# A change to a kernel

A Trainium2 kernel in raw Bass. Each change is traced through the code before it is run; then its result is given, and at the end why.

## The inputs

From the reference program:

~~~python
kernel_name = 'mk_xattn_seq_d1_seqx_r4_64a91f'
~~~

The reference program's inputs, by name, type and shape:

~~~text
x: float32 [16, 112, 320]
ctx_2048: float32 [16, 375, 512]
fside_S_0: float32 [112]
L0_xattn_W_q: float32 [320, 320]
L0_xattn_W_k: float32 [512, 320]
L0_xattn_W_v: float32 [512, 320]
L0_xattn_W_k_ip: float32 [512, 320]
L0_xattn_W_v_ip: float32 [512, 320]
L0_xattn_W_out: float32 [320, 320]
L0_xattn_b_out: float32 [320]
~~~

## The kernel

This version passes the check below. Parts that the changes do not touch are left out, as marked.

~~~python
import concourse.bass as bass
from concourse import mybir
from concourse.alu_op_type import AluOpType as ALU
from contextlib import ExitStack
F32 = mybir.dt.float32
F16 = mybir.dt.float16
ACT = mybir.ActivationFunctionType
AX = mybir.AxisListType
B, S, C = 16, 112, 320
T, E = 375, 512
NIP = 4
TX = T - NIP
H = 20
DH = C // H
P = 128
EC = E // P
CC = (C + P - 1) // P
CR = C - (CC - 1) * P
TC = T // 3
NT = 3
TROWS = [min(TC, TX - i * TC) for i in range(NT)]
NG = C // 32
HH = H // 2
VW = DH + 1 + NIP
OW = HH * 2 * VW
HALF_W = OW + HH * NIP
EPS = 1e-12
SEM_SCALE = 0.5
W_UP = 64.0
G_DOWN = 1.0 / 64.0
Q_SCALE = DH ** -0.5
NM = 10
PIECE_Q, PIECES_K, PIECES_G, PIECES_V = 0, (1, 2, 3), (4, 5, 6), (7, 8, 9)
PIECE_TURN_G = PIECES_V[0]
MAKE_STEP = {2 * k: k for k in range(NM)}
NX = 4
PIECES_TEXT, PIECE_X = (0, 1, 2), 3
TURN_STEP = {1: 0, 3: 1, 5: 2, 7: 3}
NF = 4
FINISH_STEP = {13: 0, 15: 1, 17: 2, 18: 3}
VALS_STEP, POW_STEPS, EXP_STEP = 0, (3, 4, 5, 6), 9
SOFT_AT = {(2, 0): 0, (2, 1): 1, (2, 2): 2, (3, 0): 3,
           (7, 0): 4, (7, 1): 5, (7, 2): 6, (8, 0): 7, (8, 1): 8, (8, 2): 9,
           (10, 0): 10, (10, 1): 11, (10, 2): 12, (11, 0): 13}
SOFT_LATER = 2
SOFT = len(SOFT_AT)
SOFT_NORMS, SOFT_ARGS = 4, 10
TEXT_OUT_STEP = 8
K_IP_STEP, RESIDUAL_STEP = 1, 19
POW_HEADS = H // len(POW_STEPS)
SP_ = P
TP = 3 * P
def channels(j):
    return P if j < CC - 1 else CR
class Batch:
    def __init__(self, n, odd, pair):
        self.n, self.odd, self.pair = n, odd, pair
    def next(self):
        return Batch(self.n + 1, 1 - self.odd, self.pair + self.odd)
    def last(self):
        return Batch(self.n - 1, 1 - self.odd, self.pair - (1 - self.odd))
def build(nc, x, ctx, mask, w_q, w_k, w_v, w_k_ip, w_v_ip, w_out, b_out, out):
    scratch = nc.dram_tensor("v_ip_scratch", (B * NIP, C), F32, kind="Internal").ap()
    stack = ExitStack()
    with stack:
        def sb(name, shape, dt=F32):
            return stack.enter_context(nc.sbuf_tensor(name, shape, dt))
        def ps(name, shape):
            return stack.enter_context(nc.psum_tensor(name, shape, F32))
        def sem(name):
            return stack.enter_context(nc.semaphore(name))
# ... lines 72 to 104 left out
        x_lo = sb("x_lo", [P, CC, S], F16)
        k_hi = sb("k_hi", [P, CC, T], F16)
        k_lo = sb("k_lo", [P, CC, T], F16)
        q_hi = sb("q_hi", [P, CC, 2, SP_], F16)
        q_lo = sb("q_lo", [P, CC, 2, SP_], F16)
        k_st = [sb(f"k_st{i}", [P, NG, T], F16) for i in range(2)]
        q_st = [sb(f"q_st{i}", [P, NG, 2, SP_], F16) for i in range(2)]
        gram_hi = [sb(f"gram_hi{i}", [TC, NT, TX], F16) for i in range(2)]
        gram_lo = [sb(f"gram_lo{i}", [TC, NT, TX], F16) for i in range(2)]
        gram_2hi = sb("gram_2hi", [TC, 2, TX], F16)
        val = [sb(f"val{i}", [TC, NT, H, 2 * VW], F16) for i in range(2)]
        low = sb("low", [S, 4])
        prob = sb("prob", [S, 4, T])
        pT_hi = sb("pT_hi", [TC, 2, NT, SP_], F16)
        pT_lo = sb("pT_lo", [TC, 2, NT, SP_], F16)
        prob_16 = sb("prob_16", [S, 2, TX], F16)
        dual = sb("dual", [S, 2, TX])
        quad_junk = sb("quad_junk", [S, 2, TX])
        quad = [sb(f"quad{i}", [S, H]) for i in range(2)]
        half_sb = [sb(f"half_sb{i}", [S, 2, HALF_W]) for i in range(2)]
        vals = sb("vals", [S, H, VW])
        rsum = sb("rsum", [S, H])
        nrm = sb("nrm", [S, 4, H])
        fused = sb("fused", [S, H, NIP])
        fmax = sb("fmax", [S, 3, H])
        fexp = sb("fexp", [S, H, NIP])
        fprob = sb("fprob", [S, H, NIP])
        fprob_T = sb("fprob_T", [H * NIP, S])
        text_out = sb("text_out", [S, C])
        attn = sb("attn", [S, CC * P])
        attn_hi = sb("attn_hi", [P, CC, S], F16)
        attn_lo = sb("attn_lo", [P, CC, S], F16)
        out_sb = sb("out_sb", [S, C])
        ps_score = [ps(f"ps_score{i}", [P, 512]) for i in range(2)]
        ps_pT = ps("ps_pT", [P, 512])
        ps_gram = [ps(f"ps_gram{i}", [P, 512]) for i in range(2)]
        ps_val = ps("ps_val", [P, 512])
        ps_prep = ps("ps_prep", [P, 512])
        ps_light = ps("ps_light", [P, 512])
        s_w = [sem(f"s_w{i}") for i in range(4)]
        s_wq, s_wo, s_ip = sem("s_wq"), sem("s_wo"), sem("s_ip")
        s_small = sem("s_small")
        s_ctx, s_x = sem("s_ctx"), [sem(f"s_x{i}") for i in range(2)]
        s_ctx0 = [sem(f"s_ctx0_{i}") for i in range(NT)]
        s_vip_out, s_vip_in = sem("s_vip_out"), sem("s_vip_in")
        s_kst = [sem(f"s_kst{i}") for i in range(2)]
        s_qst = [sem(f"s_qst{i}") for i in range(2)]
        s_store = sem("s_store")
        s_zero, s_const, s_qmask, s_wsplit_hi, s_wsplit_lo = (sem(n) for n in ("s_zero", "s_const", "s_qmask", "s_wsplit_hi", "s_wsplit_lo"))
        s_pool_set, s_fill, s_ipsq, s_ipdiag = sem("s_pool_set"), sem("s_fill"), sem("s_ipsq"), sem("s_ipdiag")
        s_setup_pe, s_setup_ev = sem("s_setup_pe"), sem("s_setup_ev")
        s_prep, s_prep_hi, s_prep_lo = sem("s_prep"), sem("s_prep_hi"), sem("s_prep_lo")
        s_turn, s_turn_hi, s_turn_lo = sem("s_turn"), sem("s_turn_hi"), sem("s_turn_lo")
        s_xbias, s_kip = sem("s_xbias"), sem("s_kip")
        s_score, s_low, s_prob = sem("s_score"), sem("s_low"), sem("s_prob")
        s_pT, s_pT_hi, s_pT_lo = sem("s_pT"), sem("s_pT_hi"), sem("s_pT_lo")
        s_prob_16, s_dual = sem("s_prob_16"), sem("s_dual")
        s_gram, s_val, s_quad, s_half = sem("s_gram"), sem("s_val"), sem("s_quad"), sem("s_half")
        s_vals, s_chain, s_soft, s_rn = sem("s_vals"), sem("s_chain"), sem("s_soft"), sem("s_rn")
        s_fin_exp, s_attn_hi = sem("s_fin_exp"), sem("s_attn_hi")
        s_text_out, s_fin, s_fin_ev = sem("s_text_out"), sem("s_fin"), sem("s_fin_ev")
        SETUP_BANKS = (ps_prep, ps_gram[0], ps_gram[1])
        TURN_BANKS = (*ps_score, ps_pT, ps_light)
        block = stack.enter_context(nc.Block())
        def reached(eng, s, value):
            if not (isinstance(value, int) and value <= 0):
                eng.wait_ge(s, value)
        def all_batches(eng, body, tail):
            pairs = B // 2
            body(Batch(0, 0, 0), True, True, False)
            body(Batch(1, 1, 0), True, True, True)
            with eng.Fori(1, pairs - 1) as i:
                body(Batch(2 * i, 0, i), True, True, True)
                body(Batch(2 * i + 1, 1, i), True, True, True)
            body(Batch(B - 2, 0, pairs - 1), True, False, True)
            body(Batch(B - 1, 1, pairs - 1), False, False, True)
            tail(Batch(B, 0, pairs))
        def load_rows(eng, dst, src, s):
            eng.dma_start(dst[:, 0:CC - 1, 0:C], src[0:(CC - 1) * P, :].rearrange("(c p) n -> p c n", p=P)).then_inc(s, 16)
            eng.dma_start(dst[0:CR, CC - 1, 0:C], src[(CC - 1) * P:C, :]).then_inc(s, 16)
        def load_context_weight(eng, i):
            eng.dma_start(w_raw[:, :, i, :], (w_k, w_v, w_k_ip, w_v_ip)[i].rearrange("(c p) n -> p c n", p=P)).then_inc(s_w[i], 16)
        @block.sync
        def _(sp):
            def load_ctx(a):
                sp.wait_ge(s_turn, NX * (a.n - 1) + PIECES_TEXT[-1] + 1)
                sp.dma_start(ctx_sb[:, :, :], ctx[a.n, :, :].rearrange("(c p) e -> p c e", p=TC)).then_inc(s_ctx, 16)
            def load_x(a):
                reached(sp, s_turn, NX * (a.n - 2) + PIECE_X + 1)
                reached(sp, s_xbias, a.n - 1)
                sp.dma_start(x_sb[a.odd][:, 0:C], x[a.n, :, :]).then_inc(s_x[a.odd], 16)
            def restack(dst, srcs, s):
                for quad_ in range(4):
                    ng = len(range(quad_, NG, 4))
                    for term, src in enumerate(srcs):
                        sp.dma_start(dst[32 * term:32 * term + 32, quad_::4], src[32 * quad_:32 * quad_ + 32, 0:ng]).then_inc(s, 16)
            def stack_kq(a):
                reached(sp, s_score, H * (a.n - 1))
                sp.wait_ge(s_prep_lo, NM * a.n + PIECE_Q + 1)
                restack(q_st[a.odd], (q_hi, q_hi, q_lo, q_lo), s_qst[a.odd])
                sp.wait_ge(s_prep_lo, NM * a.n + PIECES_K[-1] + 1)
                sp.wait_ge(s_kip, a.n + 1)
                restack(k_st[a.odd], (k_hi, k_lo, k_hi, k_lo), s_kst[a.odd])
            def spread_v_ip():
                sp.wait_ge(s_setup_ev, 4)
                sp.dma_start(scratch[:, :], vip_rows[:, :]).then_inc(s_vip_out, 16)
                sp.wait_ge(s_vip_out, 16)
                sp.wait_ge(s_pool_set, 1)
                vip_view = scratch.rearrange("(n b) c -> n b c", n=NIP)
                for h in range(H):
                    sp.dma_start(vip_diag[h * NIP:(h + 1) * NIP, :, h * DH:(h + 1) * DH],
                                 vip_view[:, :, h * DH:(h + 1) * DH]).then_inc(s_vip_in, 16)
            for c in range(NT):
                sp.dma_start(ctx_sb[:, c, :], ctx[0, c * TC:(c + 1) * TC, :]).then_inc(s_ctx0[c], 16)
            sp.wait_ge(s_zero, 1)
            load_x(Batch(0, 0, 0))
            for n in range(NIP):
                sp.dma_start(ip_rows[n * B:(n + 1) * B, :], ctx[:, TX + n, :]).then_inc(s_ip, 16)
            load_context_weight(sp, 2)
            load_context_weight(sp, 1)
            load_x(Batch(1, 1, 0))
            load_ctx(Batch(1, 1, 0))
            load_context_weight(sp, 3)
            sp.dma_start(bias_sb[:, :], b_out.partition_broadcast(S)).then_inc(s_small, 16)
            sp.dma_start(mask_sb[:, :], mask.rearrange("(s a) -> s a", a=1)).then_inc(s_small, 16)
            sp.wait_ge(s_const, 3)
            stack_kq(Batch(0, 0, 0))
            load_rows(sp, wo_sb, w_out, s_wo)
            def body(b, prepare, turning, finishing):
                if turning:
                    load_ctx(b.next().next())
                    load_x(b.next().next())
                if isinstance(b.n, int) and b.n == 0:
                    spread_v_ip()
                if prepare:
                    stack_kq(b.next())
            all_batches(sp, body, lambda b: None)
        @block.gpsimd
        def _(pool):
            for x_ in x_sb:
                nc.gpsimd.memset(x_[:, C:CC * P], 0.0)
            nc.gpsimd.memset(wq_sb[:, 0:CC - 1, C:CC * P], 0.0)
            for w_ in (wq_sb, wo_sb):
                last = nc.gpsimd.memset(w_[:, CC - 1, :], 0.0)
            last.then_inc(s_zero, 1)
            nc.gpsimd.memset(ident[:, :], 0.0)
            nc.gpsimd.memset(head_rows[:, :, :], 1.0).then_inc(s_fill, 1)
            pool.wait_ge(s_fill, 1)
            nc.gpsimd.affine_select(out=ident[:, :], in_=ident[:, :], compare_op=ALU.not_equal, fill=1.0,
                                    base=0, pattern=[[-1, P]], channel_multiplier=1).then_inc(s_const, 1)
            nc.gpsimd.affine_select(out=head_rows[:, :, :], in_=head_rows[:, :, :], compare_op=ALU.is_ge, fill=0.0,
                                    base=0, pattern=[[-DH, 2], [-2 * DH, 4]], channel_multiplier=1).then_inc(s_fill, 1)
            pool.wait_ge(s_fill, 2)
            nc.gpsimd.affine_select(out=head_rows[:, :, :], in_=head_rows[:, :, :], compare_op=ALU.is_ge, fill=0.0,
                                    base=DH - 1, pattern=[[DH, 2], [2 * DH, 4]], channel_multiplier=-1).then_inc(s_const, 1)
            for t_ in (*text_hi, *text_lo):
                nc.gpsimd.memset(t_[:, :, T:TP], 0.0)
            for t_ in (q_hi, q_lo, pT_hi, pT_lo):
                nc.gpsimd.memset(t_[:, :, :, S:SP_], 0.0)
            for t_ in (kip_hi, kip_lo):
                nc.gpsimd.memset(t_[:, CC - 1, :, :], 0.0)
            nc.gpsimd.memset(ident_16[:, :], 0.0).then_inc(s_fill, 1)
            pool.wait_ge(s_fill, 3)
            nc.gpsimd.affine_select(out=ident_16[:, :], in_=ident_16[:, :], compare_op=ALU.not_equal, fill=1.0,
                                    base=0, pattern=[[-1, P]], channel_multiplier=1).then_inc(s_const, 1)
            nc.gpsimd.memset(minus_half[:, :], -0.5)
            nc.gpsimd.memset(ones[:, :], 1.0)
            nc.gpsimd.memset(attn[:, C:CC * P], 0.0)
            nc.gpsimd.memset(prob[:, :, TX:T], 0.0)
            for v in val:
                nc.gpsimd.memset(v[:, :, :, DH:DH + 1], 1.0)
                nc.gpsimd.memset(v[:, :, :, VW + DH:VW + DH + 1], 0.0)
            nc.gpsimd.memset(vip_diag[:, :, :], 0.0).then_inc(s_pool_set, 1)
            def residual(a):
                pool.wait_ge(s_x[a.odd], 16 * (a.pair + 1))
                reached(pool, s_fin_ev, NF * (a.n - 1))
                nc.gpsimd.tensor_tensor(x_bias[a.odd][:, :], x_sb[a.odd][:, 0:C], bias_sb[:, :], ALU.add).then_inc(s_xbias, 1)
            def batch_k_ip(a):
                reached(pool, s_kst[1 - a.odd], 256 * (a.last().pair + 1))
                for k_, ip in ((k_hi, kip_hi), (k_lo, kip_lo)):
                    last = nc.gpsimd.tensor_copy(k_[:, :, TX:T], ip[:, :, :, bass.ds(a.n, 1)].rearrange("p c n a -> p c (n a)"))
                last.then_inc(s_kip, 1)
            pool.wait_ge(s_setup_ev, 3)
            batch_k_ip(Batch(0, 0, 0))
            pool.wait_ge(s_ipsq, 1)
            pool.wait_ge(s_pool_set, 1)
            nc.gpsimd.tensor_tensor(ip_norm[:, 2:3], ip_norm[:, 1:2], minus_half[0:B * NIP, 0:1], ALU.pow).then_inc(s_pool_set, 1)
            pool.wait_ge(s_small, 32)
            residual(Batch(0, 0, 0))
            def duals(b, h):
                g = H * b.n + h
                pool.wait_ge(s_prob_16, g + 1)
                reached(pool, s_quad, g - 1)
                nc.gpsimd.tensor_tensor(dual[:, h % 2, :], prob[:, h % 4, 0:TX], prob_16[:, h % 2, :], ALU.subtract).then_inc(s_dual, 1)
            def end(f, step):
                if step == VALS_STEP:
                    hs = half_sb[f.odd]
                    pool.wait_ge(s_half, 2 * f.n + 2)
                    reached(pool, s_text_out, f.n)
                    reached(pool, s_soft, SOFT * (f.n - 1) + SOFT_ARGS)
                    for half in range(2):
                        o = hs[:, half, 0:OW].rearrange("s (h w) -> s h w", w=2 * VW)
                        last = nc.gpsimd.tensor_tensor(vals[:, half * HH:(half + 1) * HH, :], o[:, :, 0:VW], o[:, :, VW:2 * VW], ALU.add)
                    last.then_inc(s_vals, 1)
                if step in POW_STEPS:
                    h0 = POW_STEPS.index(step) * POW_HEADS
                    pool.wait_ge(s_soft, SOFT * f.n + SOFT_NORMS)
                    nc.gpsimd.tensor_tensor(nrm[:, 3, h0:h0 + POW_HEADS], nrm[:, 2, h0:h0 + POW_HEADS],
                                            minus_half[0:S, 0:POW_HEADS], ALU.pow).then_inc(s_rn, 1)
                if step == TEXT_OUT_STEP:
                    pool.wait_ge(s_vals, f.n + 1)
                    reached(pool, s_fin_ev, NF * f.n)
                    nc.gpsimd.tensor_tensor(text_out[:, :].rearrange("s (h d) -> s h d", d=DH), vals[:, :, 0:DH],
                                            rsum[:, :].unsqueeze(2).to_broadcast([S, H, DH]), ALU.mult).then_inc(s_text_out, 1)
            duals(Batch(0, 0, 0), 0)
            def body(b, prepare, turning, finishing):
                for h in range(H):
                    if h + 1 < H:
                        duals(b, h + 1)
                    elif prepare:
                        duals(b.next(), 0)
                    if finishing:
                        end(b.last(), h)
                    if prepare and h == K_IP_STEP:
                        batch_k_ip(b.next())
                    if prepare and h == RESIDUAL_STEP:
                        residual(b.next())
            def tail(b):
                for step in range(TEXT_OUT_STEP + 1):
                    end(b.last(), step)
            all_batches(pool, body, tail)
        @block.tensor
        def _(pe):
            def split3(dst, parts_l, parts_r, chunks):
                n, total = 0, 3 * chunks
                for c in range(chunks):
                    for a, b_ in ((0, 0), (0, 1), (1, 0)):
                        last = nc.tensor.matmul(dst, parts_l(a, c), parts_r(b_, c), start=(n == 0), stop=(n == total - 1))
                        n += 1
                return last
            w = (w_hi, w_lo)
            def light_bank_free(turned, finished):
                reached(pe, s_turn_lo, turned)
                reached(pe, s_turn_hi, turned)
                reached(pe, s_fin_ev, finished)
            def turn(a, k, banks=(ps_light,)):
                bank = banks[k % len(banks)]
                if k in PIECES_TEXT:
                    i = k - PIECES_TEXT[0]
                    if isinstance(a.n, int) and a.n == 0:
                        pe.wait_ge(s_ctx0[i], 16)
                    elif i == 0:
                        pe.wait_ge(s_ctx, 16 * a.n)
                    for e in range(EC):
                        last = nc.tensor.transpose(bank[:, e * TC:(e + 1) * TC], ctx_sb[:, i, e * P:(e + 1) * P], ident[0:TC, 0:TC])
                else:
                    pe.wait_ge(s_x[a.odd], 16 * (a.pair + 1))
# ... lines 362 to 364 left out
            def make(a, k, banks=(ps_prep,)):
                bank = banks[k % len(banks)]
                text = (text_hi[a.odd], text_lo[a.odd])
                reached(pe, s_prep_lo, NM * a.n + k + 1 - len(banks))
                if k == PIECE_Q:
                    pe.wait_ge(s_turn_lo, NX * (a.n + 1))
                    pe.wait_ge(s_turn_hi, NX * (a.n + 1))
                if k == PIECES_K[0]:
                    pe.wait_ge(s_turn_lo, NX * a.n + PIECES_TEXT[-1] + 1)
                if k == PIECE_TURN_G:
                    pe.wait_ge(s_prep_hi, NM * a.n + PIECES_G[1] + 1)
                if k in PIECES_K:
                    j = k - PIECES_K[0]
                    m = channels(j)
                    last = split3(bank[0:m, 0:TX], lambda h_, e: w[h_][:, e, 0, j * P:j * P + m],
                                  lambda h_, e: text[h_][:, e, 0:TX], EC)
                elif k == PIECE_Q:
                    for j in range(CC):
                        last = split3(bank[:, j * S:(j + 1) * S], lambda h_, c: (wq_hi, wq_lo)[h_][0:channels(c), c, j * P:(j + 1) * P],
# ... lines 384 to 389 left out
                else:
                    i = k - PIECES_V[0]
                    m, n0 = TROWS[i], i * TC
                    if k == PIECE_TURN_G:
                        g, blocks = gram_hi[a.odd], bank[:, C:512].bitcast(F16)
                        for n, (i, j) in enumerate(((0, 1), (0, 2), (1, 2))):
                            nc.tensor.transpose(blocks[0:TROWS[j], n * P:n * P + TC], g[:, i, j * TC:j * TC + TROWS[j]], ident_16[0:TC, 0:TC])
                    last = split3(bank[:, 0:C], lambda h_, e: text[h_][:, e, n0:n0 + P],
                                  lambda h_, e: w[h_][:, e, 1, :], EC)
                last.then_inc(s_prep, 1)
            def scores(b, h):
                g = H * b.n + h
                if h == 0:
                    pe.wait_ge(s_kst[b.odd], 256 * (b.pair + 1))
                    pe.wait_ge(s_qst[b.odd], 256 * (b.pair + 1))
                reached(pe, s_prob, g - 1)
                nc.tensor.matmul(ps_score[h % 2][:, 0:TX], q_st[b.odd][:, h // 2, h % 2, :], k_st[b.odd][:, h // 2, 0:TX],
                                 start=True, stop=True).then_inc(s_score, 1)
            def transposes(b, h):
                g = H * b.n + h
                pe.wait_ge(s_prob, g + 1)
                reached(pe, s_pT_lo, g)
                for i in range(NT):
                    last = nc.tensor.transpose(ps_pT[0:TC, i * S:(i + 1) * S], prob[:, h % 4, i * TC:(i + 1) * TC],
                                               ident[0:S, 0:S])
                last.then_inc(s_pT, 1)
            def products(b, h):
                g = H * b.n + h
                if h == 0:
                    pe.wait_ge(s_prep_lo, NM * (b.n + 1))
                pe.wait_ge(s_pT_lo, g + 1)
                reached(pe, s_quad, g - 1)
# ... lines 422 to 424 left out
                def gram_part(i):
                    hi = pT_hi[0:TROWS[i], h % 2, i, :]
                    nc.tensor.matmul(ps_gram[h % 2][:, 0:TX], hi, gh[0:TROWS[i], i, :], start=(i == 0), stop=False, skip_group_check=True)
                    last = nc.tensor.matmul(ps_gram[h % 2][:, i * TC:TX], hi, gl[0:TROWS[i], i, i * TC:TX], start=False,
                                            stop=(i == NT - 1), skip_group_check=True)
                    if i == NT - 1:
                        last.then_inc(s_gram, 1)
                def val_part(i):
                    r = TROWS[i]
                    nc.tensor.matmul(ps_val[:, o:o + 2 * VW], pT_hi[0:r, h % 2, i, :], v[0:r, i, h, :], start=(i == 0), stop=False,
                                     skip_group_check=True)
                    nc.tensor.matmul(ps_val[:, o:o + VW], pT_lo[0:r, h % 2, i, :], v[0:r, i, h, 0:VW], start=False,
                                     stop=(i == NT - 1), skip_group_check=True)
# ... lines 438 to 443 left out
                else:
                    for i in range(NT):
                        gram_part(i)
                        val_part(i)
                nc.tensor.matmul(ps_val[:, OW + hh * NIP:OW + (hh + 1) * NIP], q_st[b.odd][:, h // 2, h % 2, :],
                                 k_st[b.odd][:, h // 2, TX:T], start=True, stop=True, skip_group_check=True).then_inc(s_val, 1)
            def finish(f, k):
                if k == 0:
# ... lines 452 to 464 left out
                last.then_inc(s_fin, 1)
            start, second = Batch(0, 0, 0), Batch(1, 1, 0)
            pe.wait_ge(s_const, 1)
            for k in range(NX):
                turn(start, k, TURN_BANKS)
# ... lines 470 to 473 left out
            pe.wait_ge(s_wsplit_lo, 1)
            make(start, PIECE_Q, SETUP_BANKS)
            pe.wait_ge(s_wsplit_lo, 2)
            for k in PIECES_K:
                make(start, k, SETUP_BANKS)
            pe.wait_ge(s_setup_ev, 1)
# ... lines 480 to 487 left out
            for k in range(NX):
                turn(second, k, TURN_BANKS)
            pe.wait_ge(s_const, 3)
            make(start, PIECES_G[0], SETUP_BANKS)
            for k in PIECES_G[1:]:
# ... lines 493 to 507 left out
            scores(start, 2)
            pe.wait_ge(s_prep_lo, NM)
            pe.wait_ge(s_setup_ev, 5)
            def body(b, prepare, turning, finishing):
                turned, finished = (NX * (b.n + 2) if turning else NX * B), (NF * (b.n - 1) if finishing else 0)
                for h in range(H):
                    if h + 3 < H:
                        scores(b, h + 3)
                    elif prepare:
                        scores(b.next(), h + 3 - H)
                    if h + 1 < H:
                        transposes(b, h + 1)
                    elif prepare:
                        transposes(b.next(), 0)
                    products(b, h)
                    if prepare and h in MAKE_STEP:
                        make(b.next(), MAKE_STEP[h])
                    if turning and h in TURN_STEP:
                        light_bank_free(turned, finished)
                        turn(b.next().next(), TURN_STEP[h])
                        turned = turned + 1
                    if finishing and h in FINISH_STEP:
                        light_bank_free(turned, finished)
                        finish(b.last(), FINISH_STEP[h])
                        finished = finished + 1
            def tail(b):
                for k in range(NF):
                    light_bank_free(NX * B, NF * (B - 1) + k)
                    finish(b.last(), k)
            all_batches(pe, body, tail)
        @block.scalar
        def _(act):
            def turn_hi(a, k, banks=(ps_light,)):
                bank = banks[k % len(banks)]
                act.wait_ge(s_turn, NX * a.n + k + 1)
                if k in PIECES_TEXT:
                    i = k - PIECES_TEXT[0]
                    last = nc.scalar.activation(text_hi[a.odd][:, :, i * TC:(i + 1) * TC],
                                                bank[:, 0:EC * TC].rearrange("p (e t) -> p e t", t=TC), ACT.Copy)
                else:
                    last = nc.scalar.activation(x_hi[:, :, :].rearrange("p c s -> p (c s)"), bank[:, 0:CC * S], ACT.Copy)
                last.then_inc(s_turn_hi, 1)
            def make_hi(a, k, banks=(ps_prep,)):
                bank = banks[k % len(banks)]
                act.wait_ge(s_prep, NM * a.n + k + 1)
                if k in PIECES_K:
                    j = k - PIECES_K[0]
                    if j == 0:
                        reached(act, s_kst[1 - a.odd], 256 * (a.last().pair + 1))
                    m = channels(j)
                    last = nc.scalar.activation(k_hi[0:m, j, 0:TX], bank[0:m, 0:TX], ACT.Copy, scale=1.0 / W_UP)
                elif k == PIECE_Q:
                    reached(act, s_qst[1 - a.odd], 256 * (a.last().pair + 1))
                    for e in range(2):
                        last = nc.scalar.activation(q_hi[:, :, e, 0:S], bank[:, 0:CC * S].rearrange("p (c s) -> p c s", s=S),
                                                    ACT.Copy, scale=q_mask[:, e:e + 1])
                elif k in PIECES_G:
# ... lines 565 to 581 left out
            def exps(b, h):
                g = H * b.n + h
                act.wait_ge(s_low, g + 1)
                reached(act, s_dual, g - 3)
                nc.scalar.activation(prob[:, h % 4, 0:TX], ps_score[h % 2][0:S, 0:TX], ACT.Exp, bias=low[:, h % 4:h % 4 + 1],
                                     scale=-1.0).then_inc(s_prob, 1)
            def probs_hi(b, h):
                g = H * b.n + h
                act.wait_ge(s_pT, g + 1)
                reached(act, s_val, g - 1)
                nc.scalar.activation(pT_hi[:, h % 2, :, 0:S], ps_pT[0:TC, 0:NT * S].rearrange("p (c s) -> p c s", s=S), ACT.Copy).then_inc(s_pT_hi, 1)
            def halve(b, h):
                g = H * b.n + h
                act.wait_ge(s_prob, g + 1)
                reached(act, s_dual, g - 1)
                nc.scalar.activation(prob_16[:, h % 2, :], prob[:, h % 4, 0:TX], ACT.Copy, scale=0.5).then_inc(s_prob_16, 1)
            def half_out(b, half):
                act.wait_ge(s_val, H * b.n + (half + 1) * HH)
                if half == 0:
                    reached(act, s_text_out, b.n - 1)
                    reached(act, s_soft, SOFT * (b.n - 2) + SOFT_ARGS)
                nc.scalar.activation(half_sb[b.odd][:, half, :], ps_val[0:S, 0:HALF_W], ACT.Copy).then_inc(s_half, 1)
            def fin_exp(f):
                act.wait_ge(s_soft, SOFT * f.n + SOFT_ARGS)
                reached(act, s_soft, SOFT * f.n)
                nc.scalar.activation(fexp[:, :, :], fused[:, :, :], ACT.Exp).then_inc(s_fin_exp, 1)
            def attn_out(f):
                act.wait_ge(s_fin, NF * f.n + 3)
                nc.scalar.activation(attn_hi[:, :, :].rearrange("p c s -> p (c s)"), ps_light[:, 0:CC * S], ACT.Copy).then_inc(s_attn_hi, 1)
            def store(f):
                act.wait_ge(s_fin_ev, NF * (f.n + 1))
                act.dma_start(out[f.n, :, :], out_sb[:, :]).then_inc(s_store, 16)
            act.wait_ge(s_zero, 1)
            load_rows(act, wq_sb, w_q, s_wq)
            load_context_weight(act, 0)
            start = Batch(0, 0, 0)
            def split_weight(hi, raw, s, loads):
                act.wait_ge(s, 16 * loads)
                nc.scalar.activation(hi, raw, ACT.Copy, scale=W_UP).then_inc(s_wsplit_hi, 1)
# ... lines 621 to 624 left out
            act.wait_ge(s_qmask, 1)
            for k in (PIECE_Q, *PIECES_K):
                make_hi(start, k, SETUP_BANKS)
            split_weight(w_hi[:, :, 1, :], w_raw[:, :, 1, :], s_w[1], 1)
            for k in range(NX):
                turn_hi(Batch(1, 1, 0), k, TURN_BANKS)
            for k in (*PIECES_G, *PIECES_V[:-1]):
                make_hi(start, k, SETUP_BANKS)
# ... lines 633 to 639 left out
            def body(b, prepare, turning, finishing):
                for h in range(H):
                    if h + 1 < H:
                        probs_hi(b, h + 1)
                    elif prepare:
                        probs_hi(b.next(), 0)
                    if prepare and h - 1 in MAKE_STEP:
                        make_hi(b.next(), MAKE_STEP[h - 1])
                    if turning and h - 1 in TURN_STEP:
                        turn_hi(b.next().next(), TURN_STEP[h - 1])
                    if finishing and FINISH_STEP.get(h - 1) == 2:
                        attn_out(b.last())
                    if h + 3 < H:
                        exps(b, h + 3)
                    elif prepare:
                        exps(b.next(), h + 3 - H)
                    if h % HH == HH - 1:
                        half_out(b, h // HH)
                    if h + 1 < H:
                        halve(b, h + 1)
                    elif prepare:
                        halve(b.next(), 0)
                    if finishing and h == EXP_STEP + (0 if prepare else SOFT_LATER):
                        fin_exp(b.last())
                    if finishing and h == H - 1:
                        store(b.last())
            def tail(b):
                fin_exp(b.last())
                attn_out(b.last())
                store(b.last())
                act.wait_ge(s_store, 16 * B)
            all_batches(act, body, tail)
        @block.vector
        def _(dve):
            def low_part(out_, psum, scale, hi):
                return nc.vector.scalar_tensor_tensor(out=out_, in0=psum, scalar=scale, in1=hi, op0=ALU.mult, op1=ALU.subtract)
            def turn_lo(a, k, banks=(ps_light,)):
                bank = banks[k % len(banks)]
                dve.wait_ge(s_turn_hi, NX * a.n + k + 1)
                if k in PIECES_TEXT:
                    i = k - PIECES_TEXT[0]
                    hi, lo = (t[a.odd][:, :, i * TC:(i + 1) * TC] for t in (text_hi, text_lo))
                    last = nc.vector.tensor_tensor(lo, bank[:, 0:EC * TC].rearrange("p (e t) -> p e t", t=TC), hi, ALU.subtract)
                else:
                    hi, lo = (t[:, :, :].rearrange("p c s -> p (c s)") for t in (x_hi, x_lo))
                    last = nc.vector.tensor_tensor(lo, bank[:, 0:CC * S], hi, ALU.subtract)
                last.then_inc(s_turn_lo, 1)
            def make_lo(a, k, banks=(ps_prep,)):
                bank = banks[k % len(banks)]
                dve.wait_ge(s_prep_hi, NM * a.n + k + 1)
                if k in PIECES_K:
                    j = k - PIECES_K[0]
                    m = channels(j)
                    if j == 0:
                        reached(dve, s_kst[1 - a.odd], 256 * (a.last().pair + 1))
                    last = low_part(k_lo[0:m, j, 0:TX], bank[0:m, 0:TX], 1.0 / W_UP, k_hi[0:m, j, 0:TX])
                elif k == PIECE_Q:
                    reached(dve, s_qst[1 - a.odd], 256 * (a.last().pair + 1))
                    for e in range(2):
                        last = low_part(q_lo[:, :, e, 0:S], bank[:, 0:CC * S].rearrange("p (c s) -> p c s", s=S),
                                        q_mask[:, e:e + 1], q_hi[:, :, e, 0:S])
                elif k in PIECES_G:
                    i = k - PIECES_G[0]
                    m, n0 = TROWS[i], i * TC
                    if i == 0:
                        reached(dve, s_val, H * (a.n - 1))
                    g, gl, v = gram_hi[a.odd], gram_lo[a.odd], val[a.odd]
                    low_part(gl[0:m, i, n0:n0 + m], bank[0:m, 0:m], G_DOWN, g[0:m, i, n0:n0 + m])
                    if i < NT - 1:
                        low_part(gl[0:m, i, n0 + m:TX], bank[0:m, m:TX - n0], 2 * G_DOWN, gram_2hi[0:m, i, n0 + m:TX])
                    last = low_part(v[0:m, i, :, VW + DH + 1:2 * VW],
                                    bank[0:m, TX - n0:T - n0].unsqueeze(1).to_broadcast([m, H, NIP]), G_DOWN, v[0:m, i, :, DH + 1:VW])
                else:
                    i = k - PIECES_V[0]
                    m = TROWS[i]
                    if k == PIECE_TURN_G:
                        r = TROWS[2]
                        nc.vector.tensor_copy(gram_hi[a.odd][0:r, 2, 0:2 * TC].rearrange("p (i t) -> p i t", t=TC),
                                              bank[0:r, C:512].bitcast(F16)[:, P:3 * P].rearrange("p (i t) -> p i t", t=P)[:, :, 0:TC])
                    last = low_part(val[a.odd][0:m, i, :, VW:VW + DH], bank[0:m, 0:C].rearrange("p (h d) -> p h d", d=DH),
                                    1.0 / W_UP, val[a.odd][0:m, i, :, 0:DH])
                last.then_inc(s_prep_lo, 1)
            def minimum(b, h):
                g = H * b.n + h
                dve.wait_ge(s_score, g + 1)
                reached(dve, s_prob, g - 3)
                nc.vector.tensor_reduce(low[:, h % 4:h % 4 + 1], ps_score[h % 2][0:S, 0:TX], AX.X, ALU.min).then_inc(s_low, 1)
            def probs_lo(b, h):
                g = H * b.n + h
                dve.wait_ge(s_pT_hi, g + 1)
                nc.vector.tensor_tensor(pT_lo[:, h % 2, :, 0:S], ps_pT[0:TC, 0:NT * S].rearrange("p (c s) -> p c s", s=S),
                                        pT_hi[:, h % 2, :, 0:S], ALU.subtract).then_inc(s_pT_lo, 1)
            def quadratic(b, h):
                g = H * b.n + h
                dve.wait_ge(s_gram, g + 1)
                dve.wait_ge(s_dual, g + 1)
                nc.vector.tensor_tensor_reduce(out=quad_junk[:, h % 2, :], in0=ps_gram[h % 2][0:S, 0:TX], in1=dual[:, h % 2, :], scale=1.0,
                                               scalar=0.0, op0=ALU.mult, op1=ALU.add,
                                               accum_out=quad[b.odd][:, h:h + 1]).then_inc(s_quad, 1)
            def soft(f, k):
                def over_ip(v):
                    return v.unsqueeze(2).to_broadcast([S, H, NIP])
                v, reduce, pair = nc.vector, nc.vector.tensor_reduce, nc.vector.tensor_tensor
                if k:
                    reached(dve, s_soft, SOFT * f.n + k)
                if k == 0:
                    dve.wait_ge(s_vals, f.n + 1)
                    dve.wait_ge(s_quad, H * (f.n + 1))
                    reached(dve, s_text_out, f.n)
                    last = v.reciprocal(rsum[:, :], vals[:, :, DH])
                elif k == 1:
                    last = pair(nrm[:, 0, :], quad[f.odd][:, :], rsum[:, :], ALU.mult)
                elif k == 2:
                    last = pair(nrm[:, 1, :], nrm[:, 0, :], rsum[:, :], ALU.mult)
                elif k == 3:
                    last = v.tensor_scalar(nrm[:, 2, :], nrm[:, 1, :], 2.0 / G_DOWN, EPS * EPS, ALU.mult, ALU.max)
                elif k == 4:
                    dve.wait_ge(s_rn, len(POW_STEPS) * (f.n + 1))
                    reached(dve, s_fin_exp, f.n)
                    last = pair(nrm[:, 0, :], nrm[:, 3, :], rsum[:, :], ALU.mult)
                elif k == 5:
                    last = pair(fused[:, :, :], vals[:, :, DH + 1:VW], over_ip(nrm[:, 0, :]), ALU.mult)
                elif k == 6:
                    inv = ip_inv[:, :, bass.ds(f.n, 1)].rearrange("s n b -> s b n").to_broadcast([S, H, NIP])
                    last = pair(fused[:, :, :], fused[:, :, :], inv, ALU.mult)
                elif k == 7:
                    ip_score = half_sb[f.odd][:, :, OW:HALF_W].rearrange("s a (h n) -> s a h n", n=NIP)
                    halves = fused[:, :, :].rearrange("s (a h) n -> s a h n", a=2)
                    last = pair(halves, halves, ip_score, ALU.subtract)
                elif k == 8:
                    last = reduce(fmax[:, 0, :], fused[:, :, :], AX.X, ALU.max)
                elif k == 9:
                    last = pair(fused[:, :, :], fused[:, :, :], over_ip(fmax[:, 0, :]), ALU.subtract)
                elif k == 10:
                    dve.wait_ge(s_fin_exp, f.n + 1)
                    last = reduce(fmax[:, 1, :], fexp[:, :, :], AX.X, ALU.add)
                elif k == 11:
                    last = v.reciprocal(fmax[:, 2, :], fmax[:, 1, :])
                elif k == 12:
                    last = v.tensor_scalar(fmax[:, 1, :], fmax[:, 2, :], mask_sb[:, 0:1], None, ALU.mult)
                else:
                    reached(dve, s_fin, NF * f.n)
                    last = pair(fprob[:, :, :], fexp[:, :, :], over_ip(fmax[:, 1, :]), ALU.mult)
                last.then_inc(s_soft, 1)
            def finish(f, k):
                dve.wait_ge(s_fin, NF * f.n + k + 1)
                if k == 0:
                    last = nc.vector.tensor_copy(fprob_T[:, :], ps_light[0:H * NIP, 0:S])
                elif k == 1:
                    dve.wait_ge(s_text_out, f.n + 1)
                    last = nc.vector.tensor_tensor(attn[:, 0:C], ps_light[0:S, 0:C], text_out[:, :], ALU.add)
                elif k == 2:
                    dve.wait_ge(s_attn_hi, f.n + 1)
                    hi, lo = (t[:, :, :].rearrange("p c s -> p (c s)") for t in (attn_hi, attn_lo))
                    last = nc.vector.tensor_tensor(lo, ps_light[:, 0:CC * S], hi, ALU.subtract)
                else:
                    reached(dve, s_store, 16 * f.n)
                    last = nc.vector.scalar_tensor_tensor(out=out_sb[:, :], in0=ps_light[0:S, 0:C], scalar=1.0 / W_UP, in1=x_bias[f.odd][:, :],
                                                          op0=ALU.mult, op1=ALU.add)
                last.then_inc(s_fin_ev, 1)
            start = Batch(0, 0, 0)
            dve.wait_ge(s_const, 2)
            nc.vector.tensor_reduce(q_mask[:, :], head_rows[:, :, :], AX.X, ALU.add).then_inc(s_chain, 1)
            dve.wait_ge(s_chain, 1)
            nc.vector.tensor_scalar(q_mask[:, :], q_mask[:, :], -Q_SCALE / W_UP, None, ALU.mult).then_inc(s_qmask, 1)
            for k in range(NX):
                turn_lo(start, k, TURN_BANKS)
            def split_weight(n, lo, raw, hi):
                dve.wait_ge(s_wsplit_hi, n + 1)
                low_part(lo, raw, W_UP, hi).then_inc(s_wsplit_lo, 1)
            split_weight(0, wq_lo[:, :, :], wq_sb[:, :, :], wq_hi[:, :, :])
            split_weight(1, w_lo[:, :, 0, :], w_raw[:, :, 0, :], w_hi[:, :, 0, :])
            make_lo(start, PIECE_Q, SETUP_BANKS)
            dve.wait_ge(s_setup_pe, 1)
            nc.vector.tensor_copy(ip_T[:, :, :].rearrange("p e t -> p (e t)"), ps_val[:, 0:EC * 64]).then_inc(s_setup_ev, 1)
            for k in PIECES_K:
                make_lo(start, k, SETUP_BANKS)
            dve.wait_ge(s_setup_pe, 2)
            dve.wait_ge(s_const, 3)
            for m, c0, c1 in ((P, 0, CC - 1), (CR, CC - 1, CC)):
                last = nc.vector.tensor_copy(kip_hi[0:m, c0:c1, :, :].rearrange("p c n b -> p (c n b)"), ps_light[0:m, c0 * 64:c1 * 64])
            last.then_inc(s_setup_ev, 1)
            dve.wait_ge(s_setup_ev, 2)
            for m, c0, c1 in ((P, 0, CC - 1), (CR, CC - 1, CC)):
                last = nc.vector.tensor_tensor(kip_lo[0:m, c0:c1, :, :].rearrange("p c n b -> p (c n b)"), ps_light[0:m, c0 * 64:c1 * 64],
                                               kip_hi[0:m, c0:c1, :, :].rearrange("p c n b -> p (c n b)"), ALU.subtract)
            last.then_inc(s_setup_ev, 1)
            split_weight(2, w_lo[:, :, 1, :], w_raw[:, :, 1, :], w_hi[:, :, 1, :])
            for k in range(NX):
                turn_lo(Batch(1, 1, 0), k, TURN_BANKS)
            dve.wait_ge(s_ip, 16 * NIP)
            nc.vector.tensor_tensor_reduce(out=ip_sq[:, :], in0=ip_rows[:, :], in1=ip_rows[:, :], scale=1.0, scalar=0.0,
                                           op0=ALU.mult, op1=ALU.add, accum_out=ip_norm[:, 0:1]).then_inc(s_chain, 1)
            dve.wait_ge(s_chain, 2)
            nc.vector.tensor_scalar(ip_norm[:, 1:2], ip_norm[:, 0:1], EPS * EPS, None, ALU.max).then_inc(s_ipsq, 1)
            for k in PIECES_G:
                make_lo(start, k, SETUP_BANKS)
            dve.wait_ge(s_pool_set, 2)
            nc.vector.tensor_scalar(ip_norm[:, 3:4], ip_norm[:, 2:3], SEM_SCALE / G_DOWN, None, ALU.mult).then_inc(s_chain, 1)
            dve.wait_ge(s_chain, 3)
            nc.vector.tensor_scalar(ip_diag[:, :], ident[0:64, 0:64], ip_norm[:, 3:4], None, ALU.mult).then_inc(s_ipdiag, 1)
            dve.wait_ge(s_setup_pe, 3)
            nc.vector.tensor_copy(vip_rows[:, :], ps_val[0:64, 0:C]).then_inc(s_setup_ev, 1)
            for k in PIECES_V[:-1]:
                make_lo(start, k, SETUP_BANKS)
            dve.wait_ge(s_setup_pe, 4)
            nc.vector.tensor_copy(ip_inv[:, :, :].rearrange("s n b -> s (n b)"), ps_light[0:S, 0:64]).then_inc(s_setup_ev, 1)
            minimum(start, 0)
            minimum(start, 1)
            make_lo(start, PIECES_V[-1], SETUP_BANKS)
            probs_lo(start, 0)
            minimum(start, 2)
            split_weight(3, wo_lo[:, :, :], wo_sb[:, :, :], wo_hi[:, :, :])
            dve.wait_ge(s_small, 32)
            def body(b, prepare, turning, finishing):
                later = 0 if prepare else SOFT_LATER
                def softly(h, place):
                    if finishing and (h - later, place) in SOFT_AT:
                        soft(b.last(), SOFT_AT[h - later, place])
                for h in range(H):
                    if h + 3 < H:
                        minimum(b, h + 3)
                    elif prepare:
                        minimum(b.next(), h + 3 - H)
                    softly(h, 0)
                    if h + 1 < H:
                        probs_lo(b, h + 1)
                    elif prepare:
                        probs_lo(b.next(), 0)
                    if prepare and h - 1 in MAKE_STEP:
                        make_lo(b.next(), MAKE_STEP[h - 1])
                    if turning and h - 1 in TURN_STEP:
                        turn_lo(b.next().next(), TURN_STEP[h - 1])
                    if finishing and h - 1 in FINISH_STEP:
                        finish(b.last(), FINISH_STEP[h - 1])
                    softly(h, 1)
                    quadratic(b, h)
                    softly(h, 2)
            def tail(b):
                for k in range(SOFT):
                    soft(b.last(), k)
                for k in range(NF):
                    finish(b.last(), k)
            all_batches(dve, body, tail)
_INS = ['x', 'ctx_2048', 'fside_S_0', 'L0_xattn_W_q', 'L0_xattn_W_k', 'L0_xattn_W_v', 'L0_xattn_W_k_ip', 'L0_xattn_W_v_ip',
        'L0_xattn_W_out', 'L0_xattn_b_out']
def kernel(**inputs):
    import numpy as np
    import concourse.bacc as bacc
    from concourse.bass_utils import run_bass_kernel_spmd
    nc = bacc.Bacc("TRN2", target_bir_lowering=False, num_devices=1)
    arrays, args = {}, []
    for name in _INS:
        a = np.ascontiguousarray(inputs[name])
        arrays[f"in_{name}"] = a
        args.append(nc.dram_tensor(f"in_{name}", a.shape, mybir.dt.from_np(a.dtype), kind="ExternalInput").ap())
    args.append(nc.dram_tensor("out_0", (B, S, C), F32, kind="ExternalOutput").ap())
    build(nc, *args)
    r = run_bass_kernel_spmd(nc, [arrays], core_ids=[0])
    return r.results[0]["out_0"]
~~~

## The check

Each version is built for the chip and then run in the instruction-level simulator with its race detector on. The run must end, and the outputs must be finite and agree with the reference within bounds. A version can fail by a data race, a semaphore race, a deadlock, NaN or inf, wrong values, a read of memory that it has not written, or a refusal by the build. The simulator fills memory that was never written with NaN and refuses most reads of bytes that still belong to an earlier tile. The race detector takes semaphore waits and drains, with what follows from them, as order. Queue order serves between TensorE's matmuls and transposes, except in the row-tile case below; on another engine it does not order a compute instruction's write after an earlier compute instruction's read, whatever the distance. It also counts as data races, when nothing orders them, two engines on one PSUM bank and 32-partition quadrant, reads included; two matmuls from different row tiles of one tiling mode into one bank and quadrant; and two Pool instructions in which different Q7 cores both read or both write the same 16 partitions, the cores being counted from each operand's start partition. A wait on an engine's compute instruction covers its earlier compute instructions. Most reads of SBUF or PSUM bytes last written under another tensor's name are refused, padding included.

## Change 1, to the kernel above

~~~diff
--- before.py
+++ after.py
@@ -184,6 +184,13 @@
             eng.dma_start(dst[0:CR, CC - 1, 0:C], src[(CC - 1) * P:C, :]).then_inc(s, 16)
         def load_context_weight(eng, i):
             eng.dma_start(w_raw[:, :, i, :], (w_k, w_v, w_k_ip, w_v_ip)[i].rearrange("(c p) n -> p c n", p=P)).then_inc(s_w[i], 16)
+        def restack(dst, srcs, terms):
+            return [(dst[32 * term:32 * term + 32, q::4], srcs[term][32 * q:32 * q + 32, 0:len(range(q, NG, 4))])
+                    for q in range(4) for term in terms]
+        def q_restack(odd, terms):
+            return restack(q_st[odd], (q_hi, q_hi, q_lo, q_lo), terms)
+        def k_restack(odd, terms):
+            return restack(k_st[odd], (k_hi, k_lo, k_hi, k_lo), terms)
         @block.sync
         def _(sp):
             def load_ctx(a):
@@ -193,18 +200,15 @@
                 reached(sp, s_turn, NX * (a.n - 2) + PIECE_X + 1)
                 reached(sp, s_xbias, a.n - 1)
                 sp.dma_start(x_sb[a.odd][:, 0:C], x[a.n, :, :]).then_inc(s_x[a.odd], 16)
-            def restack(dst, srcs, s):
-                for quad_ in range(4):
-                    ng = len(range(quad_, NG, 4))
-                    for term, src in enumerate(srcs):
-                        sp.dma_start(dst[32 * term:32 * term + 32, quad_::4], src[32 * quad_:32 * quad_ + 32, 0:ng]).then_inc(s, 16)
-            def stack_kq(a):
+            def stack_kq(a, terms=range(4)):
                 reached(sp, s_score, H * (a.n - 1))
                 sp.wait_ge(s_prep_lo, NM * a.n + PIECE_Q + 1)
-                restack(q_st[a.odd], (q_hi, q_hi, q_lo, q_lo), s_qst[a.odd])
+                for dst, src in q_restack(a.odd, terms):
+                    sp.dma_start(dst, src).then_inc(s_qst[a.odd], 16)
                 sp.wait_ge(s_prep_lo, NM * a.n + PIECES_K[-1] + 1)
                 sp.wait_ge(s_kip, a.n + 1)
-                restack(k_st[a.odd], (k_hi, k_lo, k_hi, k_lo), s_kst[a.odd])
+                for dst, src in k_restack(a.odd, terms):
+                    sp.dma_start(dst, src).then_inc(s_kst[a.odd], 16)
             def spread_v_ip():
                 sp.wait_ge(s_setup_ev, 4)
                 sp.dma_start(scratch[:, :], vip_rows[:, :]).then_inc(s_vip_out, 16)
@@ -228,7 +232,7 @@
             sp.dma_start(bias_sb[:, :], b_out.partition_broadcast(S)).then_inc(s_small, 16)
             sp.dma_start(mask_sb[:, :], mask.rearrange("(s a) -> s a", a=1)).then_inc(s_small, 16)
             sp.wait_ge(s_const, 3)
-            stack_kq(Batch(0, 0, 0))
+            stack_kq(Batch(0, 0, 0), terms=(0, 1))
             load_rows(sp, wo_sb, w_out, s_wo)
             def body(b, prepare, turning, finishing):
                 if turning:
@@ -810,12 +814,15 @@
             split_weight(0, wq_lo[:, :, :], wq_sb[:, :, :], wq_hi[:, :, :])
             split_weight(1, w_lo[:, :, 0, :], w_raw[:, :, 0, :], w_hi[:, :, 0, :])
             make_lo(start, PIECE_Q, SETUP_BANKS)
+            dve.wait_ge(s_prep_lo, PIECE_Q + 1)
+            dve.wait_ge(s_const, 3)
+            for dst, src in q_restack(0, (2, 3)):
+                nc.vector.tensor_copy(dst, src).then_inc(s_qst[0], 16)
             dve.wait_ge(s_setup_pe, 1)
             nc.vector.tensor_copy(ip_T[:, :, :].rearrange("p e t -> p (e t)"), ps_val[:, 0:EC * 64]).then_inc(s_setup_ev, 1)
             for k in PIECES_K:
                 make_lo(start, k, SETUP_BANKS)
             dve.wait_ge(s_setup_pe, 2)
-            dve.wait_ge(s_const, 3)
             for m, c0, c1 in ((P, 0, CC - 1), (CR, CC - 1, CC)):
                 last = nc.vector.tensor_copy(kip_hi[0:m, c0:c1, :, :].rearrange("p c n b -> p (c n b)"), ps_light[0:m, c0 * 64:c1 * 64])
             last.then_inc(s_setup_ev, 1)
@@ -824,6 +831,10 @@
                 last = nc.vector.tensor_tensor(kip_lo[0:m, c0:c1, :, :].rearrange("p c n b -> p (c n b)"), ps_light[0:m, c0 * 64:c1 * 64],
                                                kip_hi[0:m, c0:c1, :, :].rearrange("p c n b -> p (c n b)"), ALU.subtract)
             last.then_inc(s_setup_ev, 1)
+            dve.wait_ge(s_prep_lo, PIECES_K[-1] + 1)
+            dve.wait_ge(s_kip, 1)
+            for dst, src in k_restack(0, (2, 3)):
+                nc.vector.tensor_copy(dst, src).then_inc(s_kst[0], 16)
             split_weight(2, w_lo[:, :, 1, :], w_raw[:, :, 1, :], w_hi[:, :, 1, :])
             for k in range(NX):
                 turn_lo(Batch(1, 1, 0), k, TURN_BANKS)
~~~

### Trace

1. Hunks in order.
 - Shared helpers: `restack(dst, srcs, terms)` now returns slice pairs; `q_restack` and `k_restack` bind `q_st`/`k_st` with their sources.
 - SP: the old `restack` goes; `stack_kq(a, terms=range(4))` issues the DMAs and increments `s_qst`/`s_kst` by 16 each.
 - SP setup: batch 0 uses `terms=(0, 1)`.
 - DVE, after `make_lo(start, PIECE_Q)`: waits on `s_prep_lo` 1 and `s_const` 3 (moved up), then eight `tensor_copy` into `q_st[0]`, each +16 on `s_qst[0]`.
 - DVE, after `kip_lo`: waits on `s_prep_lo` 4 and `s_kip` 1, then eight copies into `k_st[0]`, each +16 on `s_kst[0]`.

2. Helper shapes. NG = 10, so q = 0,1,2,3 gives counts 3,3,2,2. For q=0, term=2: dst `q_st[0][64:96, 0::4]` is [32,3,2,128]; src `q_lo[0:32, 0:3]` is [32,3,2,128]. For q=3, term=3: dst `[96:128, 3::4]` takes groups 3 and 7, [32,2,2,128]; src `q_lo[96:128, 0:2]` matches. The largest group is 9 (q=1), inside 10. The sources by term are unchanged: `srcs[2] = srcs[3] = q_lo` for q, and `k_hi`, `k_lo` for k. Terms 0,1 plus 2,3 cover partitions 0..127 for every group exactly once. The loop order (quadrant, then term) is the old one.

3. Later batches. `stack_kq(b.next())` uses `range(4)`, so 16 DMAs of +16 give 256 per visit, as before. The waits `reached(sp, s_score, ...)`, `s_prep_lo`, `s_kip` remain in `stack_kq`; none is lost with the removed block.

4. Counts for batch 0. SP adds 8 x 16 = 128 and DVE adds 8 x 16 = 128 on each semaphore, 256 together. PE `scores` at h=0 waits for `256 * (b.pair + 1)` = 256. Can 256 be met without one of the sources? Batch 2 also increments `s_qst[0]`; it must not start early. Its `stack_kq` waits for `s_score` >= 20, so every score of batch 0 has been issued after the 256 wait on PE. It also waits for `s_prep_lo` >= 21, which follows batch 1's `make_hi`/`make_lo` that waited on `s_qst[0]` 256. The K part further waits for `s_kip` >= 3, after Pool's own 256 wait for batch 1. No wait uses a partial number, so the order among the two sources is immaterial, and the 256 holds all sixteen.

5. Is the increment of 16 on a compute instruction legal, and on a semaphore that DMAs also use? The Trainium skill's page "Trainium Kernel Development and Optimization" says DMA semaphores step by 16 and compute ones by 1, and the DMA page advises a dedicated semaphore that is 0 at first DMA use. Here DVE can reach +16 before SP's first DMA on `s_qst[0]`, since both are released by the same `s_prep_lo` and `s_const`. Arithmetically this does not matter: additions commute, and each DMA still contributes its full 16. Whether a build check rejects the mix is not visible in the printed lines; the risk stays open but no line turns it into a failure.

6. q reads on DVE. Are all source bytes written and ordered? `q_lo[:, :, e, 0:S]` is written by two `low_part` instructions in `make_lo`; the second increments `s_prep_lo`, and the wait for 1 covers both. The VectorE page warns that the drain does not make a same-engine read after write safe; the explicit semaphore wait supplies the order. Columns 112..127 come from Pool's `memset(t_[:, :, :, S:SP_], 0.0)`, issued before the third `s_const` increment; the wait for 3 covers it. Thus the early position of `s_const` 3 is needed here, and it still precedes the `kip_hi` writes.

7. Could that moved wait hang? Pool reaches the third `s_const` after only `s_fill` waits that Pool itself satisfies. It closes.

8. k reads on DVE. `k_hi[0:m, j, 0:TX]` comes from ACT, and DVE already waited `s_prep_hi` 4 through `make_lo`. `k_lo` is DVE's own, covered by `s_prep_lo` 4. For j=2 only 64 partitions are written, but q=2,3 read chunks 0 and 1 only, so partitions 64..127 of chunk 2 are not touched. Columns TX..T are written by `batch_k_ip`, whose last copy increments `s_kip`; the wait for 1 covers both tensors.

9. Could `dve.wait_ge(s_kip, 1)` deadlock? Pool's `batch_k_ip(Batch(0,0,0))` waits `s_setup_ev` 3. The increments are `ip_T` (1), `kip_hi` (2), `kip_lo` (3), and the third is immediately before the new wait. `a.last().pair` is -1, so its `s_kst[1]` wait is for 0 and is skipped. Nothing on Pool before it needs later DVE work. No cycle.

10. Destination conflicts. SP's DMAs write partitions 0..63 of `q_st[0]`/`k_st[0]`, DVE writes 64..127; disjoint. PE reads both only after 256. Overwrites of the sources: ACT and DVE wait `s_qst[0]`/`s_kst[0]` 256 before batch 1's `q_hi`, `q_lo`, `k_hi`, `k_lo`; Pool waits `s_kst[0]` 256 before TX..T. Each now includes DVE's copies. The eight copies write different groups or partitions, so they do not meet each other.

11. Operand rules. Each copy has one fp16 SBUF input, 32 partitions, starts at 0/32/64/96. Input and output quadrants differ; the VectorE page's hold condition treats that as a held start, and its hang needs two SBUF tensor inputs, which a copy lacks. Starts on 375-element rows may be only 2-byte aligned, which is the fp16 element size. Dimensions are at most partition plus three. No space is added.

12. Weighing. Values are unchanged copies; counts total 256; reads and overwrites are covered. The riskiest new access is the read of `k_hi`/`k_lo` columns TX..T, closed by `dve.wait_ge(s_kip, 1)`. The remaining doubt is a check on the mixed DMA and DVE increments. The forecast is a pass.

Verdict before the run: it passes the check (chance of passing: 75 in 100).

### Result

The version passed the check.

## Why change 1 passed

A near version failed with a data race:

~~~text
RaceCondition: Serialization hazard (Pool instruction with Q7 core 4 writing SBUF partitions 64-79 then Pool instruction with Q7 core 0 writing SBUF partitions 64-79): the earlier instruction is Pool instruction #36 and engine Pool is only synchronized with Pool instructions through #26 when the current instruction issues; two Q7 cores both reading, or both writing, the same 16 SBUF partitions at the same time can corrupt data and hang the Pool engine (seen on trn2 hardware). Make the Pool engine wait for the earlier instruction's completion before it issues the current one.
Earlier instruction:
[cut]
~~~

From that version to this one:

~~~diff
--- before.py
+++ after.py
@@ -289,13 +289,6 @@
                     last = nc.gpsimd.tensor_copy(k_[:, :, TX:T], ip[:, :, :, bass.ds(a.n, 1)].rearrange("p c n a -> p c (n a)"))
                 last.then_inc(s_kip, 1)
-            pool.wait_ge(s_prep_lo, PIECE_Q + 1)
-            for dst, src in q_restack(0, (2, 3)):
-                nc.gpsimd.tensor_copy(dst, src).then_inc(s_qst[0], 16)
             pool.wait_ge(s_setup_ev, 3)
             batch_k_ip(Batch(0, 0, 0))
-            pool.wait_ge(s_prep_lo, PIECES_K[-1] + 1)
-            pool.wait_ge(s_kip, 1)
-            for dst, src in k_restack(0, (2, 3)):
-                nc.gpsimd.tensor_copy(dst, src).then_inc(s_kst[0], 16)
             pool.wait_ge(s_ipsq, 1)
             pool.wait_ge(s_pool_set, 1)
@@ -822,4 +815,8 @@
             split_weight(1, w_lo[:, :, 0, :], w_raw[:, :, 0, :], w_hi[:, :, 0, :])
             make_lo(start, PIECE_Q, SETUP_BANKS)
+            dve.wait_ge(s_prep_lo, PIECE_Q + 1)
+            dve.wait_ge(s_const, 3)
+            for dst, src in q_restack(0, (2, 3)):
+                nc.vector.tensor_copy(dst, src).then_inc(s_qst[0], 16)
             dve.wait_ge(s_setup_pe, 1)
             nc.vector.tensor_copy(ip_T[:, :, :].rearrange("p e t -> p (e t)"), ps_val[:, 0:EC * 64]).then_inc(s_setup_ev, 1)
@@ -827,5 +824,4 @@
                 make_lo(start, k, SETUP_BANKS)
             dve.wait_ge(s_setup_pe, 2)
-            dve.wait_ge(s_const, 3)
             for m, c0, c1 in ((P, 0, CC - 1), (CR, CC - 1, CC)):
                 last = nc.vector.tensor_copy(kip_hi[0:m, c0:c1, :, :].rearrange("p c n b -> p (c n b)"), ps_light[0:m, c0 * 64:c1 * 64])
@@ -836,4 +832,8 @@
                                                kip_hi[0:m, c0:c1, :, :].rearrange("p c n b -> p (c n b)"), ALU.subtract)
             last.then_inc(s_setup_ev, 1)
+            dve.wait_ge(s_prep_lo, PIECES_K[-1] + 1)
+            dve.wait_ge(s_kip, 1)
+            for dst, src in k_restack(0, (2, 3)):
+                nc.vector.tensor_copy(dst, src).then_inc(s_kst[0], 16)
             split_weight(2, w_lo[:, :, 1, :], w_raw[:, :, 1, :], w_hi[:, :, 1, :])
             for k in range(NX):
~~~

The riskiest choice is which engine restacks partitions 64 to 127 of `q_st[0]` and `k_st[0]`. The line that keeps it right is `nc.vector.tensor_copy(dst, src).then_inc(s_qst[0], 16)`, with its `s_kst[0]` twin.

The near version issued these copies on `nc.gpsimd`. Pool cores are counted from the operand's start partition. An output starting at 64 puts core 0 on partitions 64-79, while an output starting at 0 puts core 4 there. The message names core 4, then core 0, on those partitions, with Pool synchronized only through #26 and the earlier instruction at #36. Likely the later one is a restack copy with term 2; the earlier is a start-0 write, perhaps a setup memset. The message, as cut here, does not print either. The rule that decides comes from the message and is real on trn2. VectorE has no such cores, so it drops out.

The moved copies still need ordered sources. `dve.wait_ge(s_prep_lo, PIECE_Q + 1)` covers DVE's own `q_lo`, and `dve.wait_ge(s_const, 3)` covers Pool's padding zeros. `dve.wait_ge(s_kip, 1)` covers columns TX to T. SP adds 128 and DVE adds 128, making the 256 that the first scores await.

The trace in hindsight. The forecast was right. Steps 4, 6, 8 and 9 decided it: full count, ordered sources, no cycle.

Step 11 is false three times. "Input and output quadrants differ" fails for two of the eight copies in each set: 64 to 64 (q=2, term 2) and 96 to 96 (q=3, term 3). "The VectorE page's hold condition treats that as a held start" is also wrong: the condition compares inputs with the last read from that memory and outputs with the last write, not input with output. The third is "its hang needs two SBUF tensor inputs, which a copy lacks": only the earlier instruction of the pair needs them, and a copy in a 2-port perf mode can be the later one. None affects the verdict: no VectorE instruction in the printed code has two SBUF tensor inputs that start in different quadrants.

Step 5's doubt is settled for the build and checker: mixed DMA and DVE increments passed. The Trainium skill's 16-for-DMA, 1-for-compute rule leaves the chip open. Steps 4 and 10 take it that the left-out lines call `scores(start, 0)` first; the printed calls for batch 0 begin with `scores(start, 2)`.

To carry over. When partition-shifting copies move between engines, check the engine's own rule for the shifted output: on Pool, cores count from the operand's start partition, so a start-64 write needs a wait on an earlier unsynchronized start-0 write of the same partitions. On VectorE, check the semaphore waits on the copied sources.
